# A change to a kernel

A Trainium2 kernel in raw Bass. Each change is traced through the code before it is run; then its result is given, and at the end why.

## The inputs

From the reference program:

~~~python
kernel_name = 'mk_adj_ffn_d4_adj_r2_f04b1a'
~~~

The reference program's inputs, by name, type and shape:

~~~text
x: float32 [16, 512, 128]
adj: int32 [16, 512, 512]
L0_gnn_Wq: float32 [128, 128]
L0_gnn_bq: float32 [128]
L0_gnn_Wk: float32 [128, 128]
L0_gnn_bk: float32 [128]
L0_gnn_Wv: float32 [128, 128]
L0_gnn_bv: float32 [128]
L0_gnn_Wo: float32 [128, 128]
L0_gnn_bo: float32 [128]
L0_ffn_W_ih: float32 [512, 128]
L0_ffn_W_hh: float32 [512, 128]
L0_ffn_b_ih: float32 [512]
L0_ffn_b_hh: float32 [512]
L0_ffn_W_lin: float32 [2, 128]
L0_ffn_b_lin: float32 [2]
L0_ffn_fw_att: float32 [1, 128]
L0_ffn_bw_att: float32 [1, 128]
L1_gnn_Wqkv: float32 [384, 128]
L1_gnn_bqkv: float32 [384]
L1_gnn_Wo: float32 [128, 128]
L1_gnn_bo: float32 [128]
L1_gnn_ln1_g: float32 [128]
L1_gnn_ln1_b: float32 [128]
L1_gnn_W1: float32 [512, 128]
L1_gnn_b1: float32 [512]
L1_gnn_W2: float32 [128, 512]
L1_gnn_b2: float32 [128]
L1_gnn_ln2_g: float32 [128]
L1_gnn_ln2_b: float32 [128]
L1_ffn_attention_mask: float32 [8, 1, 1, 2048]
L1_ffn_wr: float32 [128, 1]
L1_ffn_br: float32 [1]
L1_ffn_w1: float32 [128, 512]
L1_ffn_b1: float32 [512]
L1_ffn_w2: float32 [512, 128]
L1_ffn_b2: float32 [128]
L2_gnn_W: float32 [128, 128]
L2_gnn_a: float32 [256]
L2_ffn_Wr: float32 [128, 8]
L2_ffn_br: float32 [8]
L2_ffn_ln_g: float32 [8, 128]
L2_ffn_ln_b: float32 [8, 128]
L2_ffn_W1: float32 [8, 128, 512]
L2_ffn_b1: float32 [8, 512]
L2_ffn_W2: float32 [8, 512, 128]
L2_ffn_b2: float32 [8, 128]
L3_gnn_W: float32 [128, 128]
L3_gnn_a: float32 [1, 256]
L3_ffn_ln1_w: float32 [128]
L3_ffn_ln2_w: float32 [128]
L3_ffn_wq: float32 [128, 128]
L3_ffn_wk: float32 [64, 128]
L3_ffn_wv: float32 [64, 128]
L3_ffn_wo: float32 [128, 128]
L3_ffn_router_w: float32 [8, 128]
L3_ffn_w1: float32 [8, 341, 128]
L3_ffn_w2: float32 [8, 128, 341]
L3_ffn_w3: float32 [8, 341, 128]
~~~

## The kernel

This version passes the check below. Parts that the changes do not touch are left out, as marked.

~~~python
from contextlib import ExitStack
import numpy as np
import concourse.bass as bass
from concourse import mybir
F32 = mybir.dt.float32
BF16 = mybir.dt.bfloat16
I32 = mybir.dt.int32
ALU = mybir.AluOpType
ACT = mybir.ActivationFunctionType
AX = mybir.AxisListType
P = 128
B = 16
N = 512
D = 128
T = N // P
BIG = 1e30
E_ = 8
TOP = 2
WIDE = 512
# ... lines 20 to 22 left out
ROW = D + 4
RING = 5
SLOTS = E_ * OWN + 16 * P
# ... lines 26 to 28 left out
        self.nc, self.ctx, self.tag, self.sems = nc, ctx, tag, []
        ctx.callback(self.clear)
    def sb(self, name, shape, dt=F32):
        return self.ctx.enter_context(self.nc.sbuf_tensor(f"{self.tag}_{name}", shape, dt))
# ... lines 33 to 39 left out
        first = min(numbers, default=0)
        for n, after in zip(numbers, numbers[1:] + [None]):
# ... lines 42 to 45 left out
class Chain:
    def __init__(self, engine, sem, base=0):
        self.engine, self.sem, self.base, self.n = engine, sem, base, 0
    def step(self, ins):
        ins.then_inc(self.sem, 1)
        self.n += 1
    def settle(self):
        self.engine.wait_ge(self.sem, self.base + self.n)
class Core:
    def __init__(self, nc, ctx, dram):
        m = Mem(nc, ctx, "core")
        self.nc, self.dram = nc, dram
        self.x_res = m.sb("x_res", [P, B, T, D])
        self.mid = m.sb("mid", [P, B, T, D])
        self.x_stat = m.sb("x_stat", [P, B, T, 2])
# ... lines 61 to 69 left out
        self.rows = [nc.dram_tensor(f"routed_rows{i}", [SLOTS, ROW], F32, kind="Internal").ap() for i in range(2)]
        self.y_rows = [nc.dram_tensor(f"expert_rows{i}", [1 + 2 * B * N + TILES * WIDE, D], F32, kind="Internal").ap() for i in range(2)]
# ... lines 72 to 81 left out
        lo, hi = SPAN[k]
        sp.dma_start(self.params[k % 2][:, 0:hi - lo], self.dram["weights"][:, lo:hi]).then_inc(self.params_in[k], 16)
    def param(self, k, name):
        lo, n = PLACE[name]
        return self.params[k % 2][:, lo - SPAN[k][0]:lo - SPAN[k][0] + n]
def apart(engine, core):
    engine.sem_inc(core.passed[engine.engine], 1)
class Spare:
    def __init__(self, core, k):
        self.region, self.at = core.params[k % 2], SPAN[k][1] - SPAN[k][0]
    def sb(self, shape, dt=F32):
        words = int(np.prod(shape[1:])) * (2 if dt == BF16 else 4) // 4
        flat_ap = self.region[:, self.at:self.at + words]
        self.at += words
        assert self.at <= self.region.shape[1]
        if dt != F32:
            flat_ap = flat_ap.bitcast(dt)
        if len(shape) == 2:
            return flat_ap
        return flat_ap.rearrange("p (a b) -> p a b", a=shape[1])
# ... lines 102 to 116 left out
    place, span, at = {}, [], 0
# ... lines 118 to 124 left out
PLACE, SPAN, COLUMNS = spans()
# ... lines 126 to 135 left out
WRITE_STEPS = 2 * T + 1
def write_x(dve, chain, core, b, change, base, six):
    chain.step(dve.tensor_tensor(core.x_res[:, b], change, base, ALU.add))
    chain.settle()
    for t in range(T):
        chain.step(dve.bn_stats(six[:, t, :], core.x_res[:, b, t, :]))
    chain.settle()
    for t in range(T):
        chain.step(dve.bn_aggr(core.x_stat[:, b, t, :], six[:, t, :]))
    chain.settle()
# ... lines 146 to 158 left out
def rsqrt_stats(dve, done, rstd, shift, stat, scratch, term, eps, rms=False):
    chain = Chain(dve, done)
# ... lines 161 to 176 left out
def flat(ap):
    return ap.rearrange("p a b -> p (a b)")
# ... lines 179 to 182 left out
        six = m.sb("six", [P, T, 6])
        two = m.sb("two", [P, T, 2])
# ... lines 185 to 210 left out
def each_graph(engine, graph):
    for b in range(B):
        graph(b, b % 2, first=b == 0, last=b == B - 1)
def all_graphs(engine, graph):
    graph(0, 0, first=True)
# ... lines 216 to 219 left out
def mha_stage(core, k, tag, heads, head_dim, groups, scale, out_res, sym=False, rope=False, from_xn=False, route=None):
    nc = core.nc
    with ExitStack() as ctx:
        m = Mem(nc, ctx, tag)
        items = 4 * T * groups
# ... lines 225 to 230 left out
        xn = [spare.sb([P, T, D]) for s in range(2)]
# ... lines 232 to 235 left out
        v32 = [m.sb(f"v32{s}", [P, T, heads, 32]) for s in range(2)]
# ... lines 237 to 240 left out
        ncos, nsin, part = (m.sb("ncos", [P, N]), m.sb("nsin", [P, N]), spare.sb([P, 4, N])) if rope else (None,) * 3
        total = [m.sb(f"total{s}", [P, T, 4]) for s in range(2)]
        ORDER = (2, 0, 1, 3) if rope else range(T)
        projections = 4
        tile_of = lambda n: ORDER[n // 4 % T]
        keys = lambda t: t + 1 if rope else T
        probT = m.sb("probT", [P, 4, T, N]) if rope or from_xn else core.mid[:, :, :, :].rearrange("p (j u) t d -> p j u (t d)", j=4)
# ... lines 248 to 252 left out
        six, two = m.sb("six", [P, T, 6]), m.sb("two", [P, T, 2])
        misc = [m.ps(f"misc{i}") for i in range(2)]
        score = [m.ps(f"score{i}") for i in range(2)]
        tpose = [m.ps(f"tpose{i}") for i in range(2)]
        o_ps = [m.ps(f"o{g}") for g in range(groups)]
        route_ps = m.ps("route")
        count_ps = route_ps[:, T * E_:]
        names = ["stat_done", "half_mean", "adj_in", "xn_ready", "batch_free", "xt_in_psum", "xT_ready",
                 "proj_done", "qk_ready", "v_ready", "score_done", "score_taken", "prob_ready", "prob_free",
                 "probT_act", "probT_dve", "pv_done", "oT_ready", "back_done", "ctx_ready", "ctxt_in_psum",
                 "ctxT_ready", "attn_done", "chain", "const_set", "sym_chain", "tail", "adj_zero", "sym_done", "v_done", "adj_free", "rot_ready", "v32_set",
                 "zeros_set"]
# ... lines 265 to 271 stand in the diff
        wq, wk, wv, wo = (core.param(k, w + tag[-1]) for w in ("wq", "wk", "wv", "wo"))
        if rope:
            wqr, wkr = core.param(k, "wqr3"), core.param(k, "wkr3")
            cos, sin, ln1w = core.param(k, "cos"), core.param(k, "sin"), core.param(k, "ln1w")
# ... lines 276 to 289 left out
        def _(pool):
# ... lines 291 to 297 left out
            def normalise(b):
                pool.wait_ge(S["xT_ready"], b + 1)
                pool.tensor_tensor(xn[b % 2][:, :, :], core.mid[:, b], over_features(core.rms[:, b]), ALU.mult)\
                    .then_inc(S["xn_ready"], 1)
            def graph(b, s, first=False, last=False):
                if rope:
                    pool.wait_ge(S["qk_ready"], 4 * b + 2 + 1)
                    if first:
# ... lines 306 to 313 stand in the diff
                            .then_inc(S["rot_ready"], 1)
                    pool.wait_ge(S["rot_ready"], 5 * b + 4 + 5)
                    pool.wait_ge(S["qk_ready"], 4 * b + 4 + 1)
                    pool.tensor_tensor(kT[s][:, :], part[:, 2, :], part[:, 3, :], ALU.add).then_inc(S["rot_ready"], 1)
# ... lines 318 to 322 left out
                pool.tensor_tensor(xn[s][:, :, :], xn[s][:, :, :], over_features(shift[:, b]), ALU.add)\
                    .then_inc(S["xn_ready"], 1)
# ... lines 325 to 332 left out
            pool.sem_inc(S["rot_ready"], 5)
            router.constants(pool)
            normalise(0)
            for b in range(B + 5):
                if b < B:
# ... lines 338 to 349 stand in the diff
            pe.sem_inc(S["pv_done"], 1)
            pe.wait_ge(core.params_in[k], 16)
            def rows_in(b, s):
                pe.wait_ge(S["xn_ready"], b + 1)
                if rope:
                    pe.wait_ge(S["v_ready"], b + 1)
                else:
                    pe.wait_ge(S["qk_ready"], projections * b + 1)
# ... lines 358 to 360 left out
            def project(b, n):
# ... lines 362 to 390 left out
            def scores(b, s, n):
# ... lines 392 to 394 left out
                elif n % (4 * T) == 0:
                    pe.wait_ge(S["qk_ready"], projections * b + 2 * g + 2 + 1)
                pe.wait_ge(S["score_taken"], items * b + n + 1)
# ... lines 398 to 401 left out
            def transposes(b, n):
                pe.wait_ge(S["prob_ready"], items * b + n + 1)
                half_n = (items * b) // 2 if isinstance(b, int) else b * (items // 2)
                pe.wait_ge(S["probT_act"] if n % 2 == 0 else S["probT_dve"], half_n + n // 2 + 1)
                for u in range(keys(tile_of(n))):
# ... lines 407 to 424 stand in the diff
                    pe.wait_ge(S["qk_ready"], 4 * (b + 2) + 4 + 1)
                for g in range(groups):
                    pe.wait_ge(S["oT_ready"], groups * (b + 1) + g + 1)
                    for t in range(T):
                        last = pe.transpose(misc[g][:, t * P:(t + 1) * P], oT[g][:, t * P:(t + 1) * P], core.ident[:, :])
                    last.then_inc(S["back_done"], 1)
            def turn_ctx(b):
                pe.wait_ge(S["ctx_ready"], groups * (b + 1))
# ... lines 433 to 435 left out
            def project_out(b):
                pe.wait_ge(S["ctxT_ready"], b + 1)
                for t in range(T):
                    last = pe.matmul(misc[1][:, t * D:(t + 1) * D], ctxT[:, t * P:(t + 1) * P], wo, start=True, stop=True)
                last.then_inc(S["attn_done"], 1)
            def graph(b, s, first=False, last=False):
# ... lines 442 to 450 stand in the diff
                        transposes(b - 1, items + n - LAG)
                    if not first:
                        if n == at["back"]:
# ... lines 454 to 462 left out
                    if not last:
                        if n == at["rows"]:
                            rows_in(b + 1, 1 - s)
                        if n in at["early"]:
                            early(b + 1, at["early"].index(n))
# ... lines 468 to 476 stand in the diff
                if x >= 2 and x % 2 == 0:
                    pe.wait_ge(S["r_marked"], x // 2)
                router.turn(pe, x, route_ps)
# ... lines 480 to 482 left out
            def routing(p, n):
                if p % 2 and 0 <= (p - 3) // 2 < B // 2:
                    if n in (4, 10):
                        route_turn(p - 3 + n // 10)
                    if n in (7, 13):
                        router.rate(pe, p - 3 + n // 10, route_ps)
# ... lines 489 to 503 stand in the diff
            for p in range(B, B + 3):
                for n in range(items):
                    routing(p, n)
        @block.scalar
        def _(act):
            act.sem_inc(S["probT_act"], 1)
            act.wait_ge(core.params_in[k], 16)
            if rope:
                act.mul(ncos[:, :], cos, -scale).then_inc(S["const_set"], 1)
                act.mul(nsin[:, :], sin, -scale).then_inc(S["const_set"], 1)
            else:
                act.mul(neg_bq[:, 0:groups], bq, -scale).then_inc(S["const_set"], 1)
                act.wait_ge(S["const_set"], 1)
# ... lines 517 to 524 stand in the diff
                    .then_inc(S["probT_act"], 1)
            def take_qk(b, n):
                act.wait_ge(S["proj_done"], projections * b + n + 1)
                g, bank = n // 2, misc[(n + 1) % 2]
                if n % 2:
                    ins = act.activation(kT[g][:, :], bank[:, :], ACT.Identity, bias=bk[:, g:g + 1])
                else:
                    for j in range(4):
                        rows = slice(32 * j, 32 * j + 32)
                        ins = act.activation(qT[g][j][rows, :], bank[rows, :], ACT.Identity, bias=neg_bq[rows, g:g + 1],
# ... lines 535 to 541 stand in the diff
                act.copy(ctxT[:, :], misc[0][:, :]).then_inc(S["ctxT_ready"], 1)
            def routing(p, n):
                if p % 2 and 0 <= (p - 3) // 2 < B // 2:
                    if n in (2, 6):
                        router.normal(act, p - 3 + n // 6)
# ... lines 547 to 550 left out
            def graph(b, s, first=False, last=False):
                for n in range(items):
                    act.wait_ge(S["score_taken"], items * b + n + 1 + 2)
                    tile = prob[:, n % PR, 0:keys(tile_of(n)) * P]
                    sums = {"accum_out": total[s][:, tile_of(n), n % 4:n % 4 + 1]} if rope else {}
# ... lines 556 to 576 left out
            act.sem_inc(S["oT_ready"], groups)
            if not rope:
                act.sem_inc(S["qk_ready"], 1)
# ... lines 580 to 591 left out
        def _(dve):
            if not rope:
                rsqrt_stats(dve, S["stat_done"], rstd[:, :, :], shift[:, :, :], core.x_stat, scratch[:, :, :], term[:, :, :], LN_EPS)
            dve.sem_inc(S["batch_free"], 2)
            dve.sem_inc(S["score_taken"], 2)
            dve.sem_inc(S["probT_dve"], 1)
            dve.sem_inc(S["xT_ready"], 2)
            dve.sem_inc(S["v_ready"], 1)
            if rope:
                dve.sem_inc(S["qk_ready"], 1)
# ... lines 602 to 605 left out
            if rope:
                dve.wait_ge(S["const_set"], 2)
# ... lines 608 to 615 stand in the diff
                    .then_inc(S["probT_dve"], 1)
            def take_rows(b):
                dve.wait_ge(S["xt_in_psum"], b + 1)
                if rope:
# ... lines 620 to 632 stand in the diff
                if rope:
                    dve.tensor_copy(v32[s][:, :, :, :], got).then_inc(S["v_ready"], 1)
                else:
                    dve.tensor_tensor(v32[s][:, :, :, 0:head_dim], got,
                                      bv.rearrange("p (h d) -> p h d", h=heads).unsqueeze(1).broadcast_to([P, T, heads, head_dim]),
                                      ALU.add).then_inc(S["v_ready"], 1)
            def join_adj(b, s, piece):
# ... lines 640 to 645 left out
                elif piece == 2:
                    chain.settle()
                    for t in range(T):
                        own = mask[s][:, t, t * P:(t + 1) * P]
# ... lines 650 to 654 left out
            def normalise(b, s):
                chain = Chain(dve, S["chain"], b * groups)
                for g in range(groups):
                    dve.wait_ge(S["back_done"], groups * b + g + 1)
                    o = misc[g][:, :].rearrange("p (t j c) -> p t j c", t=T, j=4)
                    chain.step(dve.reciprocal(rinv[:, :, :], total[s][:, :, :] if rope else o[:, :, :, head_dim]))
                    chain.settle()
                    dve.tensor_tensor(ctx_tok[:, :, 4 * g * head_dim:4 * (g + 1) * head_dim].rearrange("p t (j c) -> p t j c", j=4),
                                      o[:, :, :, 0:head_dim], rinv[:, :, :].unsqueeze(3).broadcast_to([P, T, 4, head_dim]),
                                      ALU.mult).then_inc(S["ctx_ready"], 1)
                    dve.wait_ge(S["ctx_ready"], groups * b + g + 1)
            def take_out(b, s):
                dve.wait_ge(S["attn_done"], b + 1)
                base = core.mid[:, b] if rope else xn[s][:, :, :] if from_xn else core.x_res[:, b]
# ... lines 669 to 715 left out
            def graph(b, s, first=False, last=False):
# ... lines 717 to 748 left out
                    routing(b, n)
            JOIN = [at["adj"] + i for i in (1, 2, 3, 5)] if sym else []
# ... lines 751 to 758 stand in the diff
                    join_adj(0, 0, piece)
            each_graph(dve, graph)
            for n in range(items - LAG, items):
# ... lines 762 to 771 left out
def attn_stage(core, k, tag, out_res, sym=False):
# ... lines 773 to 781 left out
    with ExitStack() as ctx:
# ... lines 783 to 788 left out
        xn, base = spare.sb([P, T, D]), spare.sb([P, T, D])
# ... lines 790 to 792 left out
        rows = [[m.sb(f"{c}_rows{s}", [P, heads, N], BF16) for s in range(2)] for c in "qk"]
# ... lines 794 to 797 left out
        v32 = [m.sb(f"v32{s}", [P, T, heads, 32]) for s in range(2)]
        seen = [m.sb(f"seen{i}", [P, N]) for i in range(2)]
# ... lines 800 to 802 left out
        row = [m.sb(f"row{g}", [12, N], BF16) for g in range(2)]
# ... lines 804 to 807 left out
        six, two = m.sb("six", [P, T, 6]), m.sb("two", [P, T, 2])
        misc = [m.ps(f"misc{i}") for i in range(2)]
        score = [m.ps(f"score{i}") for i in range(2)]
        turned = [m.ps(f"turned{i}") for i in range(3)]
        o_ps = m.ps("o")
# ... lines 813 to 818 left out
        S = {n: m.sem(n) for n in names}
# ... lines 820 to 908 left out
            def normalise(x):
                need(pool, "xt_in_psum", x)
                pool.tensor_tensor(xn[:, :, :], core.x_res[:, x], over_features(rstd[:, x]), ALU.mult).then_inc(S["half_mean"], 1)
                need(pool, "half_mean", x + 1)
                pool.tensor_tensor(xn[:, :, :], xn[:, :, :], over_features(shift[:, x]), ALU.add).then_inc(S["xn_ready"], 1)
# ... lines 914 to 964 left out
                    pool.tensor_tensor(base[:, :, :], base[:, :, :], over, ALU.add).then_inc(S["base_ready"], 1)
                else:
                    pool.tensor_tensor(base[:, :, :], core.x_res[:, x], over, ALU.add).then_inc(S["base_ready"], 1)
# ... lines 968 to 1004 left out
            def project(x, s, c):
                need(pe, "xT_ready", x + 1)
                if c == 0:
                    if not sym:
                        need(pe, "maskT_ready", 2 * (x - 2) + 2)
                    need(pe, "out_taken", x - 3)
                    need(pe, "high_ready", 2 * x - 1)
                pe.matmul(misc[1 - c][:, :], w_qk[c][:, :], xT[s][:, :], start=True, stop=True).then_inc(S["proj_done"], 1)
# ... lines 1013 to 1057 left out
            def values(b, s, quad):
                g, u = quad // 4, quad % 4
                if u == 0:
                    need(pe, "v_ready", b + 1)
                    need(pe, "oT_ready", 2 * b + g)
                need(pe, "prob_ready", ITEMS * b + 4 * quad + 4)
                for j in range(4):
                    last = pe.matmul(o_ps[32 * j:32 * j + 32, :], v32[s][:, u, 4 * g + j, :], prob[:, (4 * quad + j) % RING, :],
                                     start=(u == 0), stop=(u == T - 1))
                last.then_inc(S["pv_done"], 1)
# ... lines 1068 to 1210 left out
            def normalise(x, g):
                need(dve, "back_done", 2 * x + g + 1)
                o = misc[g][:, :].rearrange("p (t j c) -> p t j c", t=T, j=4)
                dve.reciprocal(rinv[:, :, :], o[:, :, :, head_dim]).then_inc(S["ctx_chain"], 1)
                need(dve, "ctx_chain", 2 * x + g + 1)
                dve.tensor_tensor(ctx_tok[:, :, 4 * g * head_dim:4 * (g + 1) * head_dim].rearrange("p t (j c) -> p t j c", j=4),
                                  o[:, :, :, 0:head_dim], rinv[:, :, :].unsqueeze(3).broadcast_to([P, T, 4, head_dim]),
                                  ALU.mult).then_inc(S["ctx_ready"], 1)
                need(dve, "ctx_ready", 2 * x + g + 1)
# ... lines 1220 to 1269 left out
def lstm_stage(core, k):
    nc = core.nc
    C = 8
    CB = C * B
    CHUNKS = N // C
    BLOCK = 64
    PART = 4 * BLOCK
    PARTS = B * N // PART
    LAG = 4
    STEPS = 7
    UNIT = 64.0
    BIT = float(1 << 23)
    GATE = [3, 0, 1, 2]
    HALF = [0.5, 0.5, 0.5, 1.0]
# ... lines 1284 to 1288 left out
        xn = [m.sb(f"xn{s}", [P, 4, D]) for s in range(4)]
# ... lines 1290 to 1300 left out
        gate_bias, bias_rest, bias_cut = m.sb("gate_bias", [P, 4]), m.sb("bias_rest", [P, 4]), m.sb("bias_cut", [P, 4], BF16)
        bias_parts = m.sb("bias_parts", [P, 12])
        bias_rows, hot, which = m.sb("bias_rows", [12, P], BF16), m.sb("hot", [12, 4, CB], BF16), m.sb("which", [12, 4])
# ... lines 1304 to 1312 left out
        forward, both = m.sb("forward", [P, 1]), m.sb("both", [P, 1])
# ... lines 1314 to 1316 left out
        six = [m.sb(f"six{s}", [P, T, 6]) for s in range(2)]
# ... lines 1318 to 1326 left out
        S = {n: m.sem(n) for n in names}
        par = lambda name: core.param(k, name)
        block = ctx.enter_context(nc.Block())
        def columns(first, n, tile=None):
# ... lines 1331 to 1383 left out
            def project(c, s, n):
                g = GATE[n]
                out = gates[s][:, (n - 1) * CB:n * CB] if n else out_gates[s][:, 0:CB]
                pe.matmul(out, w_in[:, g * P:(g + 1) * P], columns(c * CB, CB), start=False, stop=n in (0, 3))
# ... lines 1388 to 1464 left out
            def step(g, s, t):
                act.wait_ge(S["gates_done"], g + 1)
                act.activation(act5[:, 1:4, :], gates[s][:, 0:3 * CB].rearrange("p (g c) -> p g c", g=3)[:, :, t * B:(t + 1) * B],
                               ACT.Tanh, scale=1.0 / UNIT).then_inc(S["tanh_ready"], 1)
                act.wait_ge(S["og_done"], g + 1)
                act.activation(act5[:, 0, :], out_gates[s][:, t * B:(t + 1) * B], ACT.Tanh, scale=1.0 / UNIT).then_inc(S["og_ready"], 1)
                act.wait_ge(S["c_ready"], g + 1)
                act.activation(tanh_c[:, :], act5[:, 4, :], ACT.Tanh, scale=0.5).then_inc(S["tc_ready"], 1)
# ... lines 1473 to 1493 left out
            def normalise(slot, b, t):
                return dve.tensor_scalar(slot, core.x_res[:, b, t, :], rstd[:, b, t:t + 1], shift[:, b, t:t + 1], ALU.mult, ALU.add)
# ... lines 1496 to 1528 left out
                dve.tensor_copy(bias_parts[:, 4 * i:4 * i + 4], bias_cut[:, :]).then_inc(S["bias_cut"], 1)
# ... lines 1530 to 1540 left out
            dve.sem_inc(S["bias_set"], 1)
# ... lines 1542 to 1664 left out
def ffn1_stage(core, k):
    nc = core.nc
    H = 4
    with ExitStack() as ctx:
# ... lines 1669 to 1671 left out
        half = m.sb("half", [P, T])
# ... lines 1673 to 1677 left out
        six = m.sb("six", [P, T, 6])
# ... lines 1679 to 1682 left out
        out_ps = [m.ps(f"out_ps{s}") for s in range(2)]
        names = ["stat_done", "y_chain", "y_ready", "y_in_psum", "yT_ready", "hid_done", "hid_free",
                 "out_done", "half_set", "r_chain", "r_ready", "norm_ready", "chain", "take_chain", "out_taken", "biased"]
        S = {n: m.sem(n) for n in names}
        par = lambda name: core.param(k, name)
# ... lines 1688 to 1742 left out
            def graph(b, s, first=False, last=False):
                pe.wait_ge(S["yT_ready"], b + 1)
                ffn_tiles(pe, hid_ps, S["hid_done"], S["hid_free"], par("f1w1"), yT[s][:, :], H * b, H)
                if not last:
                    rows_in(b + 1, 1 - s)
                pe.wait_ge(S["hid_free"], H * (b + 1) + 4)
                pe.wait_ge(S["out_taken"], b + 1)
                for t in range(T):
                    for n in range(H):
                        ins = pe.matmul(out_ps[s][:, t * D:(t + 1) * D], hid[s][:, n, t * P:(t + 1) * P],
                                        par("f1w2")[:, n * D:(n + 1) * D], start=(n == 0), stop=(n == H - 1))
                ins.then_inc(S["out_done"], 1)
# ... lines 1755 to 1758 left out
            act.sem_inc(S["hid_free"], 4)
# ... lines 1760 to 1763 left out
            def graph(b, s, first=False, last=False):
                for n in range(H):
                    act.wait_ge(S["hid_done"], H * b + n + 1)
                    act.activation(hid[s][:, n, :], hid_ps[n][:, :], ACT.Relu, bias=par("f1b1")[:, n:n + 1])\
                        .then_inc(S["hid_free"], 1)
                if not last:
                    rows_in(b + 1, 1 - s)
# ... lines 1771 to 1773 left out
        def _(dve):
            rsqrt_stats(dve, S["stat_done"], rstd[:, :, :], shift[:, :, :], core.x_stat, scratch[:, :, :], term[:, :, :], LN_EPS)
            dve.sem_inc(S["out_taken"], 2)
# ... lines 1777 to 1783 left out
                dve.tensor_tensor(r[s][:, :, :], o, y_biased[s][:, :, :], ALU.add).then_inc(S["out_taken"], 1)
# ... lines 1785 to 1804 left out
            def graph(b, s, first=False, last=False):
                take(b, s)
                if not first:
                    give(b - 1, 1 - s)
            STEPS = 2 + T + WRITE_STEPS
            each_graph(dve, graph)
            give(B - 1, 1)
class Rows:
    def __init__(self, m, core, S, source, shifted=True):
        self.core, self.S, self.source, self.shifted = core, S, source, shifted
        self.rstd, self.shift = m.sb("rstd", [P, B, T]), m.sb("shift", [P, B, T])
        self.scratch, self.term = m.sb("scratch", [P, B, T]), m.sb("term", [P, B, T])
        self.xn = [m.sb(f"xn{s}", [P, T, D]) for s in range(3)]
# ... lines 1818 to 1820 left out
    def scales_known(self, pool):
        pool.wait_ge(self.S["stat_done"], STATS[not self.shifted])
    def normalise_all(self, pool):
        def graph(b, s, first=False, last=False):
            self.normalise(pool, b)
        self.scales_known(pool)
        each_graph(pool, graph)
    def normalise(self, pool, b):
        S, xn = self.S, self.xn[b % 3][:, :, :]
        pool.wait_ge(S["xn_free"], b + 1)
        if not self.shifted:
            pool.tensor_tensor(xn, self.source[:, b], over_features(self.rstd[:, b]), ALU.mult).then_inc(S["xn_ready"], 1)
            return
        pool.tensor_tensor(xn, self.source[:, b], over_features(self.rstd[:, b]), ALU.mult).then_inc(S["half_mean"], 1)
        pool.wait_ge(S["half_mean"], b + 1)
        pool.tensor_tensor(xn, xn, over_features(self.shift[:, b]), ALU.add).then_inc(S["xn_ready"], 1)
    NAMES = ["stat_done", "xn_free", "half_mean", "xn_ready"]
def pairs(engine, graph, first=0, last=B):
# ... lines 1839 to 1843 left out
        last = pe.transpose(bank[:, t * P:(t + 1) * P], tile[:, t, :], core.ident[:, :])
    return last
def mod_stage(core, k):
    nc = core.nc
    H = 4
    KEPT = max(1, N // 2) - 1
# ... lines 1850 to 1856 stand in the diff
        wcol = [m.sb(f"wcol{s}", [P, T]) for s in range(2)]
        wide = m.sb("wide", [P, T, P])
        earlier, later = m.sb("earlier", [P, T, N], BF16), m.sb("later", [P, T, N], BF16)
        hits = m.sb("hits", [P, 2 * T, N], BF16)
# ... lines 1861 to 1867 stand in the diff
        wrow = m.ps("wrow")
        hid_ps = [m.ps(f"hid_ps{i}") for i in range(3)]
        out_ps = [m.ps(f"out_ps{s}") for s in range(2)]
        par = lambda name: core.param(k, name)
# ... lines 1872 to 1876 left out
        def _(pool):
            for n, (tri, op, sign) in enumerate(((earlier, ALU.is_gt, 1), (later, ALU.is_ge, -1))):
                pool.memset(tri[:, :, :], 1.0).then_inc(S["tri_chain"], 1)
# ... lines 1880 to 1886 stand in the diff
            def rows_in(b):
                pe.wait_ge(S["xn_ready"], b + 1)
                turn(pe, core, tp, rows_.xn[b % 3]).then_inc(S["xt_done"], 1)
# ... lines 1890 to 1896 left out
            def spread(b):
                pe.wait_ge(S["wide_ready"], b + 1)
                turn(pe, core, wrow, wide).then_inc(S["wrow_done"], 1)
            def graph(b, s, first=False, last=False):
# ... lines 1901 to 1920 stand in the diff
            act.sem_inc(S["hid_free"], 3)
            act.wait_ge(core.params_in[k], 16)
# ... lines 1923 to 1925 left out
            def graph(b, s, first=False, last=False):
                for n in range(H):
                    act.wait_ge(S["hid_done"], H * b + n + 1)
                    act.activation(hid[s][:, n, :], hid_ps[n % 3][:, :], ACT.Gelu_apprx_tanh,
                                   bias=par("mb1")[:, n:n + 1]).then_inc(S["hid_free"], 1)
                if not last:
                    rows_in(b + 1, 1 - s)
            rows_in(0, 0)
            all_graphs(act, graph)
        @block.vector
        def _(dve):
# ... lines 1937 to 1945 stand in the diff
                dve.wait_ge(S["wcol_ready"], b + 1)
                dve.tensor_copy(wide[:, :, :], wcol[s][:, :].unsqueeze(2).broadcast_to([P, T, P])).then_inc(S["wide_ready"], 1)
            def rank_tokens(b, s):
# ... lines 1949 to 1957 stand in the diff
                chain.step(dve.scalar_tensor_tensor(coef[:, :], rank[:, :], float(KEPT), wcol[s][:, :], ALU.is_lt, ALU.mult))
                chain.settle()
            def graph(b, s, first=False, last=False):
                rank_tokens(b, s)
                if not last:
# ... lines 1963 to 1982 stand in the diff
             "r_counted", "r_chain", "r_marked", "r_table"]
    CONSTANTS = 10
    R = 2 * T
    def __init__(self, m, core, k, S, renorm, each=2):
        self.core, self.k, self.S, self.renorm, self.each = core, k, S, renorm, each
        R = self.R
# ... lines 1989 to 1991 left out
        self.scale, self.inner, self.back, self.shift = (m.sb(f"r_{n}", [P, B, T]) for n in ("scale", "inner", "back", "shift"))
        self.arg, self.term, self.half = (m.sb(f"r_{n}", [P, 2, T]) for n in ("arg", "term", "half"))
        self.rows = [m.sb(f"r_rows{s}", [P, R, ROW]) for s in range(RING)]
# ... lines 1995 to 1999 left out
        self.going, self.first = m.sb("r_going", [P, E_, R]), m.sb("r_first", [P, E_])
# ... lines 2001 to 2007 left out
        self.count, self.full, self.ends = (m.sb(f"r_{n}", [P, E_]) for n in ("count", "full", "ends"))
        self.begun, self.spent = m.sb("r_begun", [P, TILES, E_]), m.sb("r_spent", [P, TILES, E_])
        self.whose, self.left = m.sb("r_whose", [P, TILES]), m.sb("r_left", [P, TILES])
# ... lines 2011 to 2016 left out
        S = self.S
# ... lines 2018 to 2036 left out
        S = self.S
# ... lines 2038 to 2043 left out
        chain = Chain(pool, S["r_scale"], steps * g)
        these = slice(each * g, each * (g + 1))
        mean, var = self.core.x_stat[:, these, :, 0], self.core.x_stat[:, these, :, 1]
        arg, term, half = (t[:, 0:each, :] for t in (self.arg, self.term, self.half))
        scale, inner, back, shift = (t[:, these, :] for t in (self.scale, self.inner, self.back, self.shift))
# ... lines 2049 to 2077 left out
    def scatter(self, pool, g, rows):
        s = g % RING
        pool.wait_ge(self.S["r_marked"], g + 1)
        for r in rows:
            for i in range(2):
                n = g * self.R + r
                pool.indirect_dma_start(out=self.dram[:, :],
                                        out_offset=bass.IndirectOffsetOnAxis(ap=self.core.slot[:, i, n:n + 1], axis=0),
                                        in_=self.rows[s][:, r, :], in_offset=None).then_inc(self.sent[s], 16)
    def landed(self, pool, g, half):
        pool.wait_ge(self.sent[g % RING], 16 * self.R * (2 * (g // RING) + 1 + half))
    def normal(self, act, b):
        S = self.S
# ... lines 2091 to 2119 left out
        S = self.S
# ... lines 2121 to 2128 left out
    def count_picked(self, pe, g, count_ps):
        S = self.S
        R = self.R
# ... lines 2132 to 2142 left out
        self.chain = Chain(dve, self.S["r_chain"])
# ... lines 2144 to 2147 left out
        S = self.S
# ... lines 2149 to 2160 left out
        chain = self.chain
# ... lines 2162 to 2172 left out
        S = self.S
        chain, R = self.chain, self.R
# ... lines 2175 to 2181 left out
        chain, R = self.chain, self.R
        chain.settle()
        other = self.prob[:, :, :].unsqueeze(2).broadcast_to([P, R, E_, E_])
        own = self.prob[:, :, :].unsqueeze(3).broadcast_to([P, R, E_, E_])
# ... lines 2186 to 2193 left out
        chain, R = self.chain, self.R
# ... lines 2195 to 2205 left out
        chain = self.chain
# ... lines 2207 to 2219 left out
        S = self.S
        chain, R = self.chain, self.R
        line = lambda x: x[:, :, :].rearrange("p e r -> p (e r)")
        before, every = count_ps[:, 0:E_ * R], count_ps[:, E_ * R:2 * E_ * R]
# ... lines 2224 to 2240 left out
        S = self.S
        chain, R = self.chain, self.R
# ... lines 2243 to 2262 left out
        core = self.core
        t_ = Chain(dve, self.S["r_table"])
        count, full, ends, begun, spent, whose, left = self.count, self.full, self.ends, self.begun, self.spent, self.whose, self.left
# ... lines 2266 to 2349 left out
            def normalise(b):
                s = b % 2
                need(pool, "xt_done", b - 1)
                pool.tensor_tensor(xn[s][:, :, :], core.x_res[:, b], over_features(rstd[:, b]), ALU.mult).then_inc(S["half_mean"], 1)
                need(pool, "half_mean", b + 1)
                pool.tensor_tensor(xn[s][:, :, :], xn[s][:, :, :], over_features(shift[:, b]), ALU.add).then_inc(S["xn_ready"], 1)
# ... lines 2356 to 2431 left out
            def values(b, t):
                if t == 0:
                    need(pe, "h_ready", b + 1)
                    need(pe, "upd_done", b)
                need(pe, "copied", T * b + t + 1)
                for u in range(T):
                    last = pe.matmul(o_ps[:, t * D:(t + 1) * D], probT[:, t, u, :], h[b % 2][:, u, :], start=(u == 0), stop=(u == T - 1))
                if t == T - 1:
                    last.then_inc(S["v_done"], 1)
# ... lines 2441 to 2484 left out
            def project(b):
                need(act, "s_done", b + 1)
                need(act, "max_ready", b - 1)
                act.mul(s_low[b % 2][:, :], s_ps[:, 0:T], SLOPE).then_inc(S["s_low"], 1)
                need(act, "leaky", T * (b - 1))
                act.copy(s_col[b % 2][:, :], s_ps[:, 0:T]).then_inc(S["s_ready"], 1)
                need(act, "h_done", b + 1)
                need(act, "v_done", b - 1)
                act.copy(flat(h[b % 2][:, :, :]), row_ps[:, :]).then_inc(S["h_ready"], 1)
# ... lines 2494 to 2629 left out
def expert_stage(core, k, swiglu):
    nc = core.nc
    NUMBER = int(swiglu)
# ... lines 2633 to 2860 left out
def combine_stage(core, k, swiglu, store=False):
    nc = core.nc
    NUMBER = int(swiglu)
# ... lines 2864 to 3024 left out
~~~

## The check

Each version is built for the chip and then run in the instruction-level simulator with its race detector on. The run must end, and the outputs must be finite and agree with the reference within bounds. A version can fail by a data race, a semaphore race, a deadlock, NaN or inf, wrong values, a read of memory that it has not written, or a refusal by the build. The simulator fills memory that was never written with NaN and refuses most reads of bytes that still belong to an earlier tile.

## Change 1, to the kernel above

~~~diff
--- before.py
+++ after.py
@@ -265,7 +265,7 @@
         S = {n: m.sem(n) for n in names + Router.NAMES}
         router = Router(m, core, route, S, False)
         if rope:
-            at = {"rows": 0, "early": (2, 4), "values": 3, "back": 6, "ctx": 9, "out": 11, "v": 12}
+            at = {"rows": 0, "early": (2, 3, 4, 5), "values": 3, "back": 7, "ctx": 10, "out": 12, "v": 13}
         else:
             at = {"values": 3, "back": 5, "ctx": 8, "out": 10, "v": 11, "late": (12, 13), "rows": 20, "early": (22, 24),
                   "adj": 26}
@@ -306,8 +306,6 @@
                         pool.wait_ge(S["zeros_set"], 8)
                     if b >= 4:
                         pool.wait_ge(S["r_scaled"], (b - 2) // 2)
-                    if b >= 6:
-                        router.landed(pool, (b - 6) // 2, b % 2)
                     for j in range(4):
                         rows = slice(32 * j, 32 * j + 32)
                         pool.tensor_tensor(qT[s][j][rows, :], part[rows, 0, :], part[rows, 1, :], ALU.add)\
@@ -338,12 +336,12 @@
                     graph(b, b % 2, first=b == 0)
                 if b + 1 < B:
                     normalise(b + 1)
+                if b >= 5:
+                    half = (b - 5) % 2 * T
+                    router.scatter(pool, (b - 5) // 2, range(half, half + T))
                 if b % 2 and 0 <= (b - 3) // 2 < B // 2:
                     pool.wait_ge(S["tail"], (b - 1) * (2 * T + 3))
                     router.scales(pool, (b - 3) // 2)
-                if b >= 5:
-                    half = (b - 5) % 2 * T
-                    router.scatter(pool, (b - 5) // 2, range(half, half + T))
         @block.tensor
         def _(pe):
             pe.sem_inc(S["prob_free"], PR)
@@ -407,18 +405,19 @@
                     last = pe.transpose(tpose[n % 2][:, u * P:(u + 1) * P], prob[:, n % PR, u * P:(u + 1) * P],
                                         core.ident[:, :])
                 last.then_inc(S["prob_free"], 1)
-            def values(b, g, s):
-                done = b * (items // 2) + 2 * T * (g + 1) + 1
-                if g == 0:
+            def values(b, k, s):
+                t = ORDER[k]
+                own = slice(t * P, (t + 1) * P)
+                done = b * (items // 2) + 2 * (k + 1) + 1
+                if k == 0:
                     pe.wait_ge(S["v_ready"], b + 1 + 1)
-                pe.wait_ge(S["oT_ready"], groups * b + g + 1)
+                    pe.wait_ge(S["oT_ready"], b + 1)
                 pe.wait_ge(S["probT_act"], done)
                 pe.wait_ge(S["probT_dve"], done)
-                for u in range(T):
+                for u in range(keys(t)):
                     for j in range(4):
-                        first = u * P if rope else 0
-                        last = pe.matmul(o_ps[g][32 * j:32 * j + 32, first:], v32[s][:, u, 4 * g + j, :], probT[:, j, u, first:],
-                                         start=(u == 0), stop=(u == T - 1))
+                        last = pe.matmul(o_ps[0][32 * j:32 * j + 32, own], v32[s][:, u, j, :], probT[:, j, u, own],
+                                         start=(u == 0), stop=(u == t))
                 last.then_inc(S["pv_done"], 1)
             def back_rows(b, behind=True):
                 if behind:
@@ -442,9 +441,9 @@
                 for n in range(items):
                     scores(b, s, n)
                     if n == at["values"] and not first:
-                        values(b - 1, groups - 1, 1 - s)
-                    if n == at["values"] + 4 * T:
-                        values(b, 0, s)
+                        values(b - 1, T - 1, 1 - s)
+                    if n > 4 and n % 4 == at["values"]:
+                        values(b, n // 4 - 1, s)
                     if n >= LAG:
                         transposes(b, n - LAG)
                     elif not first:
@@ -468,9 +467,8 @@
                         if sym and n == at["adj"]:
                             turn_adj(b + 1, 1 - s)
                     routing(b, n)
-            def early(b, part):
-                for n in (2 * part, 2 * part + 1) if rope else (part,):
-                    project(b, n)
+            def early(b, n):
+                project(b, n)
             def route_turn(x):
                 if x:
                     pe.wait_ge(S["r_taken"], x)
@@ -489,15 +487,15 @@
                 elif p % 2 == 0 and 0 <= (p - 4) // 2 < B // 2 and n == 5:
                     route_count((p - 4) // 2)
             rows_in(0, 0)
-            early(0, 0)
-            early(0, 1)
+            for n in range(projections):
+                early(0, n)
             project_v(0)
             if sym:
                 turn_adj(0, 0)
             each_graph(pe, graph)
             for n in range(items - LAG, items):
                 transposes(B - 1, n)
-            values(B - 1, groups - 1, (B - 1) % 2)
+            values(B - 1, T - 1, (B - 1) % 2)
             back_rows(B - 1, False)
             turn_ctx(B - 1)
             project_out(B - 1)
@@ -517,8 +515,8 @@
                 act.wait_ge(S["zeros_set"], 8)
             def copy_probT(b, n):
                 act.wait_ge(S["prob_free"], items * b + n + 1 + PR)
-                if n % (4 * T) == 0:
-                    act.wait_ge(S["pv_done"], groups * b + n // (4 * T) + 1)
+                if n % 4 == 0 and b:
+                    act.wait_ge(S["pv_done"], T * (b - 1) + n // 4 + 1 + 1)
                 t, j = tile_of(n), n % 4
                 act.copy(probT[:, j, 0:keys(t), t * P:(t + 1) * P],
                          tpose[0][:, 0:keys(t) * P].rearrange("p (u q) -> p u q", u=keys(t)))\
@@ -535,7 +533,7 @@
                                              scale=-scale)
                 ins.then_inc(S["qk_ready"], 1)
             def take_o(b, g):
-                act.wait_ge(S["pv_done"], groups * b + g + 1 + 1)
+                act.wait_ge(S["pv_done"], T * (b + 1) + 1)
                 act.copy(oT[g][:, :], o_ps[g][:, :]).then_inc(S["oT_ready"], 1)
             def take_ctx(b):
                 act.wait_ge(S["ctxt_in_psum"], b + 1)
@@ -608,8 +606,8 @@
                 dve.wait_ge(S["adj_free"], 1)
             def copy_probT(b, n):
                 dve.wait_ge(S["prob_free"], items * b + n + 1 + PR)
-                if n % (4 * T) == 1:
-                    dve.wait_ge(S["pv_done"], groups * b + n // (4 * T) + 1)
+                if n % 4 == 1 and b:
+                    dve.wait_ge(S["pv_done"], T * (b - 1) + n // 4 + 1 + 1)
                 t, j = tile_of(n), n % 4
                 dve.tensor_copy(probT[:, j, 0:keys(t), t * P:(t + 1) * P],
                                 tpose[1][:, 0:keys(t) * P].rearrange("p (u q) -> p u q", u=keys(t)))\
@@ -620,13 +618,12 @@
                     dve.tensor_scalar(xT[:, :], misc[0][:, :], ln1w, None, ALU.mult).then_inc(S["xT_ready"], 1)
                 else:
                     dve.tensor_copy(xT[:, :], misc[0][:, :]).then_inc(S["xT_ready"], 1)
-            def rotate(b, half_):
-                if half_ == 0:
+            def rotate(b, n):
+                if n == 0:
                     dve.wait_ge(S["rot_ready"], 5 * b + 5)
-                for n in (2 * half_, 2 * half_ + 1):
-                    dve.wait_ge(S["proj_done"], 4 * b + n + 1)
-                    dve.tensor_tensor(part[:, n, :], misc[(n + 1) % 2][:, :], (ncos[:, :], nsin[:, :], cos, sin)[n], ALU.mult)\
-                        .then_inc(S["qk_ready"], 1)
+                dve.wait_ge(S["proj_done"], 4 * b + n + 1)
+                dve.tensor_tensor(part[:, n, :], misc[(n + 1) % 2][:, :], (ncos[:, :], nsin[:, :], cos, sin)[n], ALU.mult)\
+                    .then_inc(S["qk_ready"], 1)
             def take_v(b, s):
                 dve.wait_ge(S["v_done"], b + 1)
                 got = misc[0][:, :].rearrange("p (t h d) -> p t h d", t=T, h=heads)
@@ -751,8 +748,8 @@
             router.begin(dve)
             take_rows(0)
             if rope:
-                rotate(0, 0)
-                rotate(0, 1)
+                for n in range(projections):
+                    rotate(0, n)
                 take_v(0, 0)
             if sym:
                 for piece in range(4):
@@ -1850,7 +1847,8 @@
     with ExitStack() as ctx:
         m = Mem(nc, ctx, "mod")
         names = Rows.NAMES + ["xt_done", "xT_ready", "w_done", "wcol_ready", "wide_ready", "wrow_done",
-                              "hid_done", "hid_free", "out_done", "out_taken", "tri_set", "tri_chain", "rank_chain", "chain"]
+                              "hid_done", "hid_free", "out_done", "x_taken", "base_ready", "tri_set", "tri_chain", "rank_chain", "chain",
+                              "bias_chain", "bias_set"]
         S = {n: m.sem(n) for n in names}
         rows_ = Rows(m, core, S, core.x_res)
         xT = [m.sb(f"xT{s}", [P, N]) for s in range(2)]
@@ -1861,7 +1859,9 @@
         count = m.sb("count", [P, 2, T])
         rank, coef = m.sb("rank", [P, T]), m.sb("coef", [P, T])
         hid = [m.sb(f"hid{s}", [P, H, N]) for s in range(2)]
-        y = m.sb("y", [P, T, D])
+        base = [m.sb(f"base{s}", [P, T, D]) for s in range(2)]
+        bias_left, bias_cut = m.sb("bias_left", [P, D]), m.sb("bias_cut", [P, 3, D], BF16)
+        bias_rows, bias_ones = m.sb("bias_rows", [P, T, D], BF16), m.sb("bias_ones", [P, P], BF16)
         six = m.sb("six", [P, T, 6])
         tp = m.ps("tp")
         w_ps = m.ps("w_ps")
@@ -1880,7 +1880,18 @@
                 pool.wait_ge(S["tri_chain"], n + 1)
                 pool.affine_select(out=tri[:, :, :], in_=tri[:, :, :], compare_op=op, fill=0.0, base=0,
                                    pattern=[[sign * P, T], [-sign, N]], channel_multiplier=sign).then_inc(S["tri_set"], 1)
-            rows_.normalise_all(pool)
+            pool.memset(bias_ones[:, :], 1.0).then_inc(S["bias_set"], 1)
+            rows_.scales_known(pool)
+            def residual(b, s):
+                pool.wait_ge(S["xn_ready"], b + 1)
+                if not isinstance(b, int) or b >= 2:
+                    pool.wait_ge(S["x_taken"], b - 1)
+                apart(pool, core)
+                pool.tensor_tensor(base[s][:, :, :], rows_.xn[b % 3][:, :, :], core.x_res[:, b], ALU.add).then_inc(S["base_ready"], 1)
+            def graph(b, s, first=False, last=False):
+                rows_.normalise(pool, b)
+                residual(b, s)
+            each_graph(pool, graph)
         @block.tensor
         def _(pe):
             pe.wait_ge(core.params_in[k], 16)
@@ -1901,20 +1912,23 @@
                 ffn_tiles(pe, hid_ps, S["hid_done"], S["hid_free"], par("mw1"), xT[s][:, :], H * b, H)
                 if not last:
                     rows_in(b + 1)
+                if b >= 2:
+                    pe.wait_ge(S["x_taken"], b - 1)
+                pe.matmul(out_ps[s][:, :], bias_ones[:, :], flat(bias_rows[:, :, :]), start=True, stop=False)
                 pe.wait_ge(S["hid_free"], H * (b + 1) + 3)
-                pe.wait_ge(S["out_taken"], b + 1)
                 for t in range(T):
                     if t == T // 2 and not last:
                         weights(b + 1, 1 - s)
                     for n in range(H):
                         ins = pe.matmul(out_ps[s][:, t * D:(t + 1) * D], hid[s][:, n, t * P:(t + 1) * P],
-                                        par("mw2")[:, n * D:(n + 1) * D], start=(n == 0), stop=(n == H - 1))
+                                        par("mw2")[:, n * D:(n + 1) * D], start=False, stop=(t == T - 1 and n == H - 1))
                 ins.then_inc(S["out_done"], 1)
                 if not last:
                     spread(b + 1)
             rows_in(0)
             weights(0, 0, first=True)
             spread(0)
+            pe.wait_ge(S["bias_set"], 2)
             each_graph(pe, graph)
         @block.scalar
         def _(act):
@@ -1937,9 +1951,23 @@
             rows_.scales(dve, core.x_stat, LN_EPS)
             dve.sem_inc(S["xn_free"], 3)
             dve.wait_ge(core.params_in[k], 16)
-            dve.wait_ge(S["tri_set"], 2)
-            dve.sem_inc(S["out_taken"], 2)
-            STEPS = T - 1 + WRITE_STEPS
+            STEPS = 2 * T
+            def cut_bias():
+                chain = Chain(dve, S["bias_chain"])
+                left = par("mb2")
+                chain.step(dve.memset(bias_rows[:, :, :], 0.0))
+                for i in range(3):
+                    chain.step(dve.tensor_copy(bias_cut[:, i, :], left))
+                    chain.settle()
+                    if i < 2:
+                        chain.step(dve.tensor_tensor(bias_left[:, :], left, bias_cut[:, i, :], ALU.subtract))
+                        chain.settle()
+                        left = bias_left[:, :]
+                for i in range(3):
+                    row = slice(32 * i, 32 * i + 1)
+                    chain.step(dve.tensor_copy(bias_rows[row, :, :], bias_cut[row, i, :].unsqueeze(1).broadcast_to([1, T, D])))
+                chain.settle()
+                dve.sem_inc(S["bias_set"], 1)
             def weigh(b, s):
                 dve.wait_ge(S["w_done"], b + 1)
                 dve.tensor_scalar(wcol[s][:, :], w_ps[:, 0:T], par("mbr"), None, ALU.add).then_inc(S["wcol_ready"], 1)
@@ -1949,9 +1977,9 @@
                 chain = Chain(dve, S["rank_chain"], b * (2 * T + 2))
                 dve.wait_ge(S["wrow_done"], b + 1)
                 for t in range(T):
-                    for i, (tri, op) in enumerate(((earlier, ALU.is_ge), (later, ALU.is_gt))):
-                        chain.step(dve.scalar_tensor_tensor(hits[:, 2 * t + i, :], wrow[:, :], wcol[s][:, t:t + 1],
-                                                            tri[:, t, :], op, ALU.mult, accum_out=count[:, i, t:t + 1]))
+                    for i, (tri, op, lo, hi) in enumerate(((earlier, ALU.is_ge, 0, (t + 1) * P), (later, ALU.is_gt, t * P, N))):
+                        chain.step(dve.scalar_tensor_tensor(hits[:, 2 * t + i, lo:hi], wrow[:, lo:hi], wcol[s][:, t:t + 1],
+                                                            tri[:, t, lo:hi], op, ALU.mult, accum_out=count[:, i, t:t + 1]))
                 chain.settle()
                 chain.step(dve.tensor_tensor(rank[:, :], count[:, 0, :], count[:, 1, :], ALU.add))
                 chain.settle()
@@ -1963,20 +1991,23 @@
                     weigh(b + 1, 1 - s)
                 chain = Chain(dve, S["chain"], b * STEPS)
                 dve.wait_ge(S["out_done"], b + 1)
-                dve.tensor_tensor(y[:, :, :], out_ps[s][:, :].rearrange("p (t d) -> p t d", t=T),
-                                  par("mb2").unsqueeze(1).broadcast_to([P, T, D]), ALU.add).then_inc(S["out_taken"], 1)
-                dve.wait_ge(S["out_taken"], b + 1 + 2)
-                for t in range(T):
-                    ins = dve.scalar_tensor_tensor(y[:, t, :], y[:, t, :], coef[:, t:t + 1], rows_.xn[b % 3][:, t, :],
-                                                   ALU.mult, ALU.add)
-                    if t < T - 1:
-                        chain.step(ins)
-                ins.then_inc(S["xn_free"], 1)
+                dve.wait_ge(S["base_ready"], b + 1)
+                for t in range(T):
+                    ins = dve.scalar_tensor_tensor(core.x_res[:, b, t, :], out_ps[s][:, t * D:(t + 1) * D], coef[:, t:t + 1],
+                                                   base[s][:, t, :], ALU.mult, ALU.add)
+                ins.then_inc(S["x_taken"], 1)
+                dve.sem_inc(S["xn_free"], 1)
+                dve.wait_ge(S["x_taken"], b + 1)
+                for t in range(T):
+                    chain.step(dve.bn_stats(six[:, t, :], core.x_res[:, b, t, :]))
                 chain.settle()
-                dve.wait_ge(S["xn_free"], b + 1 + 3)
-                write_x(dve, chain, core, b, y[:, :, :], core.x_res[:, b], six)
+                for t in range(T):
+                    chain.step(dve.bn_aggr(core.x_stat[:, b, t, :], six[:, t, :]))
+                chain.settle()
                 assert chain.n == STEPS, (chain.n, STEPS)
             weigh(0, 0)
+            cut_bias()
+            dve.wait_ge(S["tri_set"], 2)
             each_graph(dve, graph)
 class Router:
     NAMES = ["r_zero", "r_const", "r_scale", "r_scaled", "r_rows", "r_turned", "r_xT", "r_rated", "r_taken", "r_low", "r_exp", "r_picked",
~~~

### Trace

1. Hunks in order.
- `at` (rope): four `early` slots (2,3,4,5); back 7, ctx 10, out 12, v 13.
- Pool `graph`: `router.landed` removed (waits on `sent`).
- Pool loop: `scatter` moved ahead of `scales`.
- `values(b, k, s)`: one query tile per call; `o_ps[0]`, `probT`, `pv_done` now T increments per graph.
- PE `graph`, `early`, prologue, epilogue: new call points.
- `copy_probT` (ACT, DVE), `take_o`: new `pv_done` thresholds.
- `rotate(b, n)`: one projection per call.
- `mod_stage`: `x_taken`, `base_ready`, `bias_chain`, `bias_set`; tiles `base`, `bias_*`; Pool `residual`; bias matmul into `out_ps`; `cut_bias`; sliced `rank_tokens`; direct write of `x_res`.

2. Shape of the stage. The new `values` ignores `groups` and uses `o_ps[0]`, which fits rope with `groups = 1`, `items = 16`. The calls of `mha_stage` are left out; the non-rope stages appear served by `attn_stage`.

3. `values` counts. Calls: k=3 of b-1 at n=3, then k=0,1,2 at n=7,11,15. `done` = 8b+2(k+1)+1: for b=0, k=0 it is 3, the seed plus the copies of items 0,2 (ACT) and 1,3 (DVE). That needs `transposes` up to item 3 issued by n=6, so LAG ≤ 3. The old code called `values(b-1)` at n=3 ahead of `transposes` and needed item 15 = `items + n - LAG` at n ≤ 2, the same bound. For b=15, k=3, `done` = 129 = 1+128, reached after the epilogue transposes. No cycle here.

4. `pv_done`. Seed 1, so `values(b,k)` complete gives 4b+k+2. `take_o(b)` waits 4b+5, that is k=3. `copy_probT(b, 4k)` waits 4(b-1)+k+2, `values(b-1,k)`, the last reader of those `probT` columns. For b=1: thresholds 2,3,4,5; the last is `values(0,3)` at n=3 of graph 1, long before item 12. `values(b,0)` waits `oT_ready` ≥ b+1, `take_o(b-1)`, before rewriting `o_ps[0]`. Writers and readers are paired.

5. `o_ps[0]` accumulation. Tile t=2 first: u=0 starts for j=0..3 in four separate quadrants, u=1,2 add. The Trainium skill, "PSUM — Partial Sum Buffer", states that a start clears written-bits over bank × quadrant but not data. The next tile starts only after the previous group has stopped, so earlier columns keep their sums. Reads cover `probT[:, j, 0:keys(t), own]`, exactly what `copy_probT` writes.

6. `early`/`rotate`. `project(b,n)` writes `misc[(n+1)%2]`; slots 2..5 end before back=7, and `back_rows` waits `qk_ready` ≥ `4 * (b + 2) + 4 + 1` in a partly printed form that is unchanged. The body of `project` and the DVE call of `rotate` in `graph` are left out. The increment sequence of `qk_ready` is unchanged.

7. The removed `router.landed`. Does it guard reuse of `rows[s]`? With `RING = 5` and 8 groups, group g reuses the slot of g-5. The removed wait ran at b=6..15, covering g=0..4. `scatter` adds 16·2·4 = 128 to `sent[s]` per half; `landed` waited 128·(2·(g//5)+1+half), so 128 then 256. Its effects:
- Data: `rows[0]` is refilled for g=5 (graphs 10, 11, written near p=13) and must follow the landing of g=0's scatter (b=5,6). The router's other methods, which may hold their own `sent` waits, are left out.
- Semaphore: in the old order, half 0 of g was issued at b=2g+5, `landed` waited 128 in graph(2g+6), then half 1 was issued. That placed the wait for 128 before the increments to 256. With no wait at 128 left in the printed code, no ambiguous threshold is printed either.
- In the old loop, iterations b=16..20 had no `graph`, so halves for g=5 (second), 6, 7 went out with no `landed` between them.

8. Does anything printed now order the scatter's read of `rows[g%5]` against the refill? Old chain: Pool `landed(0,1)` at b=7, then `rot_ready` increments, later `scales` → `r_scaled` → ACT `router.normal` for p ≥ 13. In this loop, on the printed lines, DMA completion reaches other engines through a wait on `sent`. In the printed lines `landed` is the only waiter on `sent`, and its only printed call is the removed one. With no printed wait on `sent` behind them, `r_marked`, `tail`, `r_scaled` say nothing about landing on the printed lines. The old range g=0..4 exceeds the slots that get reused (g=0..2), which fits pacing as well as protection, and `landed` itself is kept by the diff, so another caller may exist in lines 2018–2262 or at the stage end. On the printed lines, the write of `rows[0]` for g=5 has lost its edge to the indirect DMA that reads `rows[0]` for g=0.

9. `scatter` before `scales`. At odd b=5: `scatter(g=0)` waits `r_marked` ≥ 1, which rests on `scales(0)` at b=3 and routing at p=3,4; `scales(1)` comes after and is not needed. At b=17: `scatter(6)` needs `scales(6)` from b=15. No cycle is printed.

10. `mod_stage` bias. `bias_set` gets one increment from Pool and one from DVE; PE waits 2, the total. `cut_bias`: memset and the first copy touch different tiles and settle before the row copies, which start at partitions 0, 32, 64 on both sides, bf16 SBUF. `bias_left` is updated in place with equal patterns. Ones × rows sums the three parts over 512 columns, one bank, `start=True`; later matmuls add on set bits. The result is out + bias, and coef·(out+bias) + (xn + x_res) matches the old value.

11. `out_ps[s]`: PE waits `x_taken` ≥ b-1, the take of b-2, the same slot. DVE reads after `out_done`, one PSUM input only. `base[s]`: Pool waits the same count; DVE waits `base_ready` ≥ b+1, which also orders Pool's read of `x_res[:, b]` before the overwrite. `xn_free`: the bare `sem_inc` follows waits on `out_done` and `base_ready`, so both readers of `xn[b%3]` are done; with seed 3, Pool's wait b+1 pairs with graph b-3. `coef` is rewritten in the next `rank_tokens` after the `x_taken` wait. `STEPS` = 8 = 4+4.

12. Sliced `rank_tokens`. `earlier` keeps columns below t·128+p, inside 0:(t+1)·128; `later` keeps columns from t·128+p upward, inside t·128:N. The dropped columns were zero. Space grows by about 5 KiB; the total cannot be formed.

13. Weighing. The `pv_done`, `probT`, PSUM and `mod_stage` changes close on quoted waits. The open point is step 8: the ring slot `rows[0]` is rewritten for group 5 with no printed wait on `sent[0]`. A hidden wait in the router would close it, and the hidden `project` waits at the new slots are a second unknown. On the printed lines the forecast is a data race between the scatter DMA and the refill of `r_rows`.

Verdict before the run: it fails with a data race (chance of passing: 45 in 100).

### Result

The version failed with a data race.

~~~text
RaceCondition: Serialization hazard (Pool instruction with Q7 core 2 reading SBUF partitions 32-47 then Pool instruction with Q7 core 0 reading SBUF partitions 32-47): the earlier instruction completes at semaphore $105 >= 128 and engine Pool has only waited for $105 >= 0 when the current instruction issues; two Q7 cores both reading, or both writing, the same 16 SBUF partitions at the same time can corrupt data and hang the Pool engine (seen on trn2 hardware). Make the Pool engine wait for the earlier instruction's completion before it issues the current one.
Earlier instruction:
I-30627 :  PL DMACopy out=[dt.float32@routed_rows1_set:[[132, 67584], [1, 132]]] in=[dt.float32@mha3_r_rows0_set+396:[[1056, 128], [1, 132]], dt.int32@core_slot_set+67:[[128, 128], [1, 1]], R[Pool_last_index_30625]] queue=qPoolDynamic mode=Copy oob_is_err=True cce_op=AluOpType.bypass single_packet=False ant_dge_precooked=False  update:S[core_sent10]+=16
Current instruction:
I-30642 :  PL TensorTensor out=[dt.float32@mha3_qT01_set+16384:[[512, 32], [1, 512]]] in=[dt.float32@core_params0_set+242945:[[7488, 32], [1, 512]], dt.float32@core_params0_set+243457:[[7488, 32], [1, 512]]] op=AluOpType.add  update:S[mha3_rot_ready]++1
~~~

## Trying a fix

Steps 7 and 8 saw the removed `router.landed` but feared the refill of `rows[0]`; the message names another hazard. The earlier instruction reads `r_rows0` at offset 396 = 3 * 132, so r = 3, and slot column 67 = 64 + 3, so g = 0, i = 1: the last scatter of the half sent at b = 5. With four rows of two DMAs, it completes at 16 * 8 = 128. The current one writes `qT[0][1]` in `graph(6)`: its operands start at partition 32, so Q7 core 0 reads partitions 32-47, which core 2 reads for the DMA. Pool has waited only for 0. The deleted `landed(pool, 0, 0)` waited for exactly 128 there. This repair supplies that wait before the offset-partition adds; its old place leaves the new scatter order intact.

~~~diff
--- before.py
+++ after.py
@@ -307,4 +307,6 @@
                     if b >= 4:
                         pool.wait_ge(S["r_scaled"], (b - 2) // 2)
+                    if b >= 6:
+                        router.landed(pool, (b - 6) // 2, b % 2)
                     for j in range(4):
                         rows = slice(32 * j, 32 * j + 32)
~~~

Each half sent in iteration b - 1 is now awaited at 128 or 256 before the adds of `graph(b)`, for b = 6 to 15. The next half goes out only after that wait, so the counts stay unambiguous. The moved `scales` follows an unlanded scatter, but the failing run got past that at b = 5. The remaining risk is a later fault, or wrong values from the rewritten `mod_stage`, which this stop may have hidden. Chance of passing: 83 in 100.

The patched version passed the check.

The run confirms that the restored wait clears the reported hazard and that no later fault stops the check; the patched version was not run on a chip. The patch cures the fault. It gives up one part of the change, the removal of `router.landed`, and with it the overlap of the scatter with `graph(b)`'s adds, including the j=0 add, whose cores match. The hunks of `mod_stage` passed only together with the rest. The forecast's "The next half goes out only after that wait" holds for waits up to b=15: the second half of g=5, sent at b=16, follows the first with no printed wait between.

## Why change 1 failed

Two Q7 cores must not both read, or both write, the same 16 SBUF partitions at once; the rule comes from the message. In a Pool compute instruction the cores are counted from the operand's start partition, so the adds for j=1, 2 and 3 shift the cores against those of the scatter. The Trainium skill, "GPSIMD Engine Reference", states that consecutive Pool instructions are no barrier between cores.

Before the change, `router.landed(pool, (b - 6) // 2, b % 2)` stood directly before the four adds and held Pool until the half sent in the previous iteration had completed. By the message, a trn2 chip can corrupt data or hang.

The trace in hindsight. The outcome was reached by a wrong cause. Steps 7 and 8 blamed the right line and counted 128 correctly, but never looked at the four `qT` adds that follow it on Pool. Step 13 is false in "between the scatter DMA and the refill of `r_rows`": the pair is the scatter and the j=1 add. Step 8's "fits pacing as well as protection" was a guess; b=6..15 are the graphs that follow the scatters of b=5..14. The refill race rested on left-out router lines, and no run tested it alone; the patched version has the old chain back. Steps 2 and 6 also rested on left-out lines; the pass of the patched version settles their outcome for the simulator.

To carry over. When a wait on a Pool-issued indirect DMA's semaphore is removed, check the Pool compute instructions that follow it, not only reuse of the buffer. An operand that starts at partition 32, 64 or 96 puts a different Q7 core on its partitions: an input clashes with what the DMA instruction may still be reading.
